# A change to a kernel

A Trainium2 kernel in Tile. Each change is traced through the code before it is run; then its result is given, and at the end why.

## The inputs

The reference program's inputs, by name, type and shape:

~~~text
x: float32 [4, 512, 288]
cond_1152: float32 [4, 288]
L0_cond_P: float32 [288, 64]
L0_cond_W: float32 [2016, 288]
L0_cond_b: float32 [2016]
L1_cond_W_qkv: float32 [288, 864]
L1_cond_b_qkv: float32 [864]
L1_cond_W_proj: float32 [288, 288]
L1_cond_b_proj: float32 [288]
L1_cond_W_fc1: float32 [288, 1152]
L1_cond_b_fc1: float32 [1152]
L1_cond_W_fc2: float32 [1152, 288]
L1_cond_b_fc2: float32 [288]
L1_cond_W_ada: float32 [288, 1728]
L1_cond_b_ada: float32 [1728]
L2_cond_w_qkv: float32 [288, 864]
L2_cond_b_qkv: float32 [864]
L2_cond_w_proj: float32 [288, 288]
L2_cond_b_proj: float32 [288]
L2_cond_qn_g: float32 [18]
L2_cond_qn_b: float32 [18]
L2_cond_kn_g: float32 [18]
L2_cond_kn_b: float32 [18]
L2_cond_w1: float32 [288, 1152]
L2_cond_b1: float32 [1152]
L2_cond_w2: float32 [1152, 288]
L2_cond_b2: float32 [288]
L2_cond_w_ada: float32 [288, 1728]
L2_cond_b_ada: float32 [1728]
L3_cond_w_adaln: float32 [288, 1728]
L3_cond_b_adaln: float32 [1728]
L3_cond_w_qkv: float32 [288, 864]
L3_cond_b_qkv: float32 [864]
L3_cond_w_proj: float32 [288, 288]
L3_cond_b_proj: float32 [288]
L3_cond_w_gate: float32 [288, 4]
L3_cond_w1: float32 [4, 288, 1152]
L3_cond_b1: float32 [4, 1152]
L3_cond_w2: float32 [4, 1152, 288]
L3_cond_b2: float32 [4, 288]
~~~

## The kernel

This version passes the check below. Parts that the changes do not touch are left out, as marked.

~~~python
import itertools
from contextlib import ExitStack
import concourse.bass as bass
import concourse.tile as tile
from concourse import mybir
from concourse._compat import with_exitstack
from concourse.masks import make_identity
F32 = mybir.dt.float32
U32 = mybir.dt.uint32
AF = mybir.ActivationFunctionType
ALU = mybir.AluOpType
AX = mybir.AxisListType
PSUM = bass.MemoryType.PSUM
B, T, C = 4, 512, 288
NT = 4
KC, KP = 3, 96
KW, TAIL, STRIPS = 2, 32, 3
H, HD, HS = 16, 18, 32
VS = HD + 1
NG = 4
HP = 7
QP = HP * HD
QK = 2 * C
NQ = -(-QK // QP)
NO = -(-C // QP)
LO = C - (NO - 1) * QP
FF = 1152
NF = FF // 128
NE = 4
D = 64
NSK = D * (D - 1) // 2
SQUARINGS = 16
ORDER = 10
SCALE = HD ** -0.5
TS = 256
TILES = (2 * B * T + NE * (TS - 1)) // TS
EARLY = 5
HI = B * T // 128
XW = KW * 128 + STRIPS * TAIL
DIAG = 1e-30
@with_exitstack
def cond_seq_kernel(ctx: ExitStack, tc: tile.TileContext, a: dict, out: bass.AP):
# ... lines 43 to 45 left out
        def __init__(self, engine):
            self.engine = engine
        def __getattr__(self, name):
            f = getattr(self.engine, name)
            def call(*args, **kw):
                ins = f(*args, **kw)
                return tc.keep_in_program_order(ins) if pinned[0] else ins
            return call
    vector, scalar = InOrder(nc.vector), InOrder(nc.scalar)
    matmul, transpose = InOrder(nc.tensor).matmul, InOrder(nc.tensor).transpose
    dma = nc.sync.dma_start
    ctx.enter_context(nc.allow_non_contiguous_dma(reason="small vectors and padded heads"))
    const = ctx.enter_context(tc.tile_pool(name="const", bufs=1))
    wattn = ctx.enter_context(tc.tile_pool(name="wattn", bufs=2))
    wmlp = ctx.enter_context(tc.tile_pool(name="wmlp", bufs=1))
    work = ctx.enter_context(tc.tile_pool(name="work", bufs=2))
    mods = ctx.enter_context(tc.tile_pool(name="mods", bufs=1))
    ps = ctx.enter_context(tc.tile_pool(name="ps", bufs=2, space=PSUM))
    blocks = ctx.enter_context(ExitStack())
    fixed = blocks.enter_context(tc.tile_pool(name="fixed", bufs=1))
    def pmm(name):
        return ps.tile([128, 512], F32, tag="mm", name=name, bufs=3)
    def pbig(name):
        return ps.tile([128, 2, 512], F32, tag="big", name=name)
    def pacc(name):
        return ps.tile([128, 512], F32, tag="acc", name=name, bufs=1)
    def row(v):
        return v.rearrange("(o n) -> o n", o=1)
    hT = [const.tile([128, KW + 1, T], F32, name=f"hT{i}") for i in range(2)]
# ... lines 75 to 79 left out
    for b in range(B):
        xb = const.tile([128, NT, C], F32, name=f"x{b}")
        nc.scalar.dma_start(xb, a["x"][b].rearrange("(p j) c -> p j c", j=NT))
        x.append(xb)
    ident = const.tile([128, 128], F32, name="ident")
    make_identity(nc, ident)
    ones = const.tile([1, 128], F32, name="ones")
    nc.gpsimd.memset(ones, 1.0)
    eps6 = const.tile([128, 1], F32, name="eps6")
    nc.gpsimd.memset(eps6, 1e-6)
    eps5 = const.tile([128, 1], F32, name="eps5")
    nc.gpsimd.memset(eps5, 1e-5)
    varsel = const.tile([QP, HP, HD], F32, name="varsel")
# ... lines 93 to 98 left out
    scol = const.tile([QP, NQ], F32, name="scol")
# ... lines 100 to 102 left out
    def two_rows(t, c0, c1, w):
        return bass.AP(tensor=t.tensor, offset=t.offset + c0, ap=[[c1 - c0, 2], [t.ap[0][0], t.shape[0]], [1, w]])
    def kk(k):
        return KP + 1 if k == KC - 1 else KP
    def strip(i):
        return slice(i * TAIL, (i + 1) * TAIL)
    WA, WM = [], []
    def load(t, src):
        tc.keep_in_program_order(dma(t, src))
    def load_features(t, src):
        load(t[:, 0:KW, :], src[0:KW * 128].rearrange("(k p) n -> p k n", p=128))
        for i in range(STRIPS):
            load(t[strip(i), KW, :], src[KW * 128:])
    def load_attn(l, w_qkv, b_qkv, w_proj, b_proj):
        w_qkv, b_qkv, w_proj, b_proj = a[w_qkv], a[b_qkv], a[w_proj], a[b_proj]
        wqk = wattn.tile([128, KW + 1, QK], F32, tag="wqk", name=f"wqk{l}")
        load_features(wqk, w_qkv[:, 0:QK])
        wv = wattn.tile([128, KW + 1, C], F32, tag="wv", name=f"wv{l}")
        load_features(wv, w_qkv[:, QK:])
        brow = wattn.tile([1, QK], F32, tag="brow", name=f"brow{l}", bufs=1)
        load(brow, row(b_qkv[0:QK]))
        wp = wattn.tile([QP, NO, C], F32, tag="wp", name=f"wp{l}")
        nc.gpsimd.memset(wp[0:64, NO - 1, :], 0.0)
        bv = wattn.tile([QP, NO, 64], F32, tag="bv", name=f"bv{l}", bufs=1)
# ... lines 127 to 132 left out
    def to_columns(name, r):
        p = pmm(f"p_{name}")
        for m in range(NQ):
            w = min(QP, QK - m * QP)
            matmul(p[0:w, m:m + 1], r[:, m * QP:m * QP + w], ones[:, 0:1], start=True, stop=True)
        t = const.tile([QP, NQ], F32, name=name)
        nc.gpsimd.memset(t, 0.0)
        scalar.copy(t[:, 0:NQ - 1], p[0:QP, 0:NQ - 1])
        scalar.copy(t[0:w, NQ - 1:NQ], p[0:w, NQ - 1:NQ])
        return t
    def center_heads(l):
        wqk, brow = WA[l][0], WA[l][3]
        parts = wqk[:, 0:KW, :], wqk[0:STRIPS * TAIL, KW:, :]
        for i, t in enumerate([w.rearrange("p k (h d) -> p (k h) d", d=HD) for w in parts]
                              + [brow.rearrange("p (h d) -> p h d", d=HD)]):
            m = wattn.tile([t.shape[0], t.shape[1], 1], F32, tag=f"wmean{i}", name=f"wmean{i}", bufs=1)
            nc.vector.tensor_reduce(m, t, AX.X, ALU.add)
            nc.gpsimd.tensor_scalar_mul(m, m, -1.0 / HD)
            nc.gpsimd.tensor_add(t, t, m.to_broadcast(list(t.shape)))
    def projection_bias(l):
        wqk, wv, wp, brow, bv = WA[l]
        p = pmm(f"p_bv{l}")
        for m in range(NO):
            r = slice(0, QP if m < NO - 1 else LO)
            matmul(p[0:64, :C], bv[r, m, :], wp[r, m, :], start=(m == 0), stop=(m == NO - 1))
        vector.tensor_add(wp[0:64, NO - 1, :], wp[0:64, NO - 1, :], p[0:64, :C])
    def head_biases(l):
        QB[l] = to_columns(f"qkb{l}", WA[l][3])
        if l != 1:
            vector.tensor_mul(QB[l], QB[l], scol)
    QB = {}
    def load_mlp(l, w1, b1, w2, pool=None):
        w1, b1, w2 = (a[v] if isinstance(v, str) else v for v in (w1, b1, w2))
        pool = pool or wmlp
        t1 = pool.tile([128, KW + 1, FF], F32, tag="w1", name=f"w1_{l}")
        load_features(t1, w1)
        t4 = pool.tile([128, NF], F32, tag="b1", name=f"b1_{l}")
        load(t4, b1.rearrange("(f p) -> p f", p=128))
        t2 = pool.tile([128, NF, C], F32, tag="w2", name=f"w2_{l}")
        load(t2, w2.rearrange("(f p) n -> p f n", p=128))
        return t1, t2, t4
    EW = (KW + 1) * FF + NF * C + NF + C
    vw, mw = VS * H + HS - VS, 4 * HS
    store = [fixed.tile([128, max(EW, 2 * NG * T + NT * (vw + i * 2 * mw))], F32, name=f"store{i}") for i in range(2)]
    Q = [t[:, 0:NG * T].rearrange("p (g t) -> p g t", t=T) for t in store]
    K = [t[:, NG * T:2 * NG * T].rearrange("p (g t) -> p g t", t=T) for t in store]
    VW = [t[:, 2 * NG * T:2 * NG * T + NT * vw].rearrange("p (j n) -> p j n", n=vw) for t in store]
    V = [t[:, :, 0:VS * H].rearrange("p j (h r) -> p j h r", r=VS) for t in VW]
    ms = 2 * NG * T + NT * vw
    M = [store[1][:, ms + i * NT * mw:ms + (i + 1) * NT * mw].rearrange("p (j h r) -> p j h r", h=4, r=HS) for i in range(2)]
    rb = fixed.tile([QP, NO, T], F32, name="rb")
    oc = fixed.tile([QP, NO, T], F32, name="oc")
    rows = ctx.enter_context(tc.tile_pool(name="rows", bufs=1, space=bass.MemoryType.DRAM))
    zero_row = rows.tile([4, NG * T], F32, name="zero_row")
    one_row = rows.tile([4, NG * T], F32, name="one_row")
    etab = rows.tile([NE * 128, EW], F32, name="etab")
    xtab = rows.tile([B * T, XW + C], F32, name="xtab")
    mrow = rows.tile([3, B, C], F32, name="mrow")
# ... lines 191 to 210 left out
    scT = const.tile([KP + 1, KC, B], F32, name="scT")
# ... lines 212 to 217 left out
    gtab = rows.tile([6 * B, C], F32, name="gtab")
    btab = rows.tile([2, B, C], F32, name="btab")
    md = mods.tile([128, C], F32, name="md")
    nc.gpsimd.memset(md, 0.0)
    was = {}
    def load_ada(n):
        w, bias = (("L1_cond_W_ada", "L1_cond_b_ada"), ("L2_cond_w_ada", "L2_cond_b_ada"),
                   ("L3_cond_w_adaln", "L3_cond_b_adaln"))[n // 2]
        wa = was[n] = borrow(n % 2, f"wa{n}", KP + 1, 3 * KC * C).rearrange("p (k n) -> p k n", k=KC)
        cols = slice(n % 2 * 3 * C, (n % 2 + 1) * 3 * C)
        load(wa[0:KP], a[w][:, cols].rearrange("(k p) n -> p k n", p=KP))
        load(wa[KP:KP + 1, KC - 1, :], row(a[bias][cols]))
    def borrow(i, name, p, n):
        shape, tag = (([128, KW + 1, FF], "w1"), ([128, NF, C], "w2"))[i]
        t = wmlp.tile(shape, F32, tag=tag, name=name)
        return t.rearrange("p k n -> p (k n)")[0:p, 0:n]
    def modulations(ns):
        for n in ns:
            l, half = divmod(n, 2)
            if half == 0:
                mt = mts[l] = const.tile([128, 4, KW + 1, B], F32, name=f"modT{l}")
                nc.gpsimd.memset(mt, 0.0)
            gr = mods.tile([B, C], F32, tag="gr", name=f"gr{n}")
            p = pmm(f"p_mod{n}")
            for k in range(KC):
                for s in range(3):
                    matmul(p[s * 32:s * 32 + B, :C], scT[0:kk(k), k, :],
                           was[n][0:kk(k), k, s * C:(s + 1) * C], start=(k == 0), stop=(k == KC - 1))
                yield 0.5
            for s in range(2):
                q = (2 * half + s) * 32
                scalar.copy(md[q:q + B], p[s * 32:s * 32 + B, :C])
            scalar.copy(gr, p[64:64 + B, :C])
            dma(gtab[n * B:(n + 1) * B], gr)
            if half and l < 2:
                br = mods.tile([B, C], F32, tag="br", name=f"br{l}")
                load(br, row(a[("L1_cond_b_fc2", "L2_cond_b2")[l]]).to_broadcast([B, C]))
                nc.gpsimd.tensor_mul(br, br, gr)
                dma(btab[l], br)
            if n == 5:
                dma(mrow.rearrange("s b c -> (s b) c")[0:B], md[64:64 + B])
                dma(mrow.rearrange("s b c -> (s b) c")[B:2 * B], md[96:96 + B])
                dma(mrow.rearrange("s b c -> (s b) c")[2 * B:], gr)
            if n + 2 < 6:
                load_ada(n + 2)
            if half:
                pt = pmm(f"p_modT{l}")
                for k in range(KW + 1):
                    w = 128 if k < KW else TAIL
                    transpose(pt[:w, k * 128:(k + 1) * 128], md[:, k * 128:k * 128 + w], ident)
                    for i in range(1 if k < KW else STRIPS):
                        scalar.copy(mts[l][i * TAIL:i * TAIL + w, :, k, :],
                                    pt[:w, k * 128:(k + 1) * 128].rearrange("p (s r) -> p s r", r=32)[:, :, :B])
                for s in (1, 3):
                    nc.gpsimd.tensor_scalar_add(mts[l][:, s], mts[l][:, s], 1.0)
                modT.append(mts[l])
                yield 0.6
    mts = {}
    def preload():
        tc.keep_in_program_order(nc.scalar.preload_act_table_set("natural_log_exp_and_others"))
    def to_featT(dst, b, src, scale, bias, strips):
        for k in range(KW + 1):
            p = pmm(f"p_t{b}_{k}")
            w = 128 if k < KW else TAIL
            for j in range(NT):
                transpose(p[:w, j * 128:(j + 1) * 128], src[j][:, k * 128:k * 128 + w], ident)
            for i in range(1 if k < KW else strips):
                r = slice(i * TAIL, i * TAIL + w)
                scalar.activation(dst[r, k, :], p[:w, :], AF.Identity, bias=bias[r, k, b:b + 1], scale=scale[r, k, b:b + 1])
            yield
    with tc.tile_pool(name="l0", bufs=1) as l0, tc.tile_pool(name="l0w", bufs=2) as l0w, \
            tc.tile_pool(name="scratch", bufs=1, space=bass.MemoryType.DRAM) as scratch:
        X = l0.tile([D, 2 * D], F32, name="X")
        At = l0.tile([D, C], F32, name="At")
        Wt = l0.tile([D, D], F32, name="Wt")
# ... lines 293 to 302 left out
        minus = l0.tile([D, D], F32, name="minus")
# ... lines 304 to 306 left out
        Fm = l0.tile([D, D], F32, name="Fm")
        Nm = l0.tile([D, D], F32, name="Nm")
        Rh = l0.tile([D, D], F32, name="Rh")
        Hs = l0.tile([D, D], F32, name="Hs")
        def to_all(name, i, src):
            p = pbig(name)[:D, 0, :src.shape[-1]]
            matmul(p, ident[:D, i:i + 1].to_broadcast([D, D]), src, start=True, stop=True)
            return p
        def gram_step(i):
            bc = to_all(f"g_bc{i}", i, X[:, i:i + D + 1])
            rn = l0w.tile([D, 1], F32, tag="rn", name=f"rn{i}")
            vector.reciprocal(rn, bc[:, 0:1])
            vector.scalar_tensor_tensor(Fm[:, i:i + 1], X[:, i:i + 1], rn, minus[:, i:i + 1], ALU.mult, ALU.mult)
            vector.scalar_tensor_tensor(X[:, i + 1:i + D + 1], bc[:, 1:], Fm[:, i:i + 1],
                                        X[:, i + 1:i + D + 1], ALU.mult, ALU.add)
            scalar.activation(Nm[:, i:i + 1], bc[:, 0:1], AF.Sqrt, scale=0.25)
            nc.gpsimd.tensor_mul(Rh[:, i:i + 1], Fm[:, i:i + 1], Nm[:, i:i + 1])
        def sign_step(i, bc):
            h = Hs[:, i:i + 1]
            vector.tensor_scalar(h, bc[:, 0:1], 0.0, 0.5, ALU.is_lt, ALU.subtract)
            if i == D - 1:
                return
            st = l0w.tile([D, 4], F32, tag="st", name=f"st{i}")
            den, rec, num, c = (st[:, n:n + 1] for n in range(4))
            vector.tensor_scalar(den, bc[:, 0:1], h, Nm[:, i:i + 1], ALU.mult, ALU.subtract)
            vector.scalar_tensor_tensor(num, Wt[:, i:i + 1], h, Rh[:, i:i + 1], ALU.mult, ALU.add)
            vector.reciprocal(rec, den)
            vector.scalar_tensor_tensor(c, num, rec, minus[:, i:i + 1], ALU.mult, ALU.mult)
            vector.scalar_tensor_tensor(Wt[:, i + 1:], bc[:, 1:], c, Wt[:, i + 1:], ALU.mult, ALU.add)
        def skew_and_exp():
            WT = [borrow(0, "WT0", KP, NSK + 1), borrow(1, "WT1", KP, NSK + 1),
                  l0.tile([KP + 1, NSK + 1], F32, name="WT2")]
# ... lines 339 to 343 left out
            for g in range(4):
                wr = l0w.tile([126, 4, C], F32, tag="wr", name=f"wr{g}")
# ... lines 346 to 366 left out
            vs = l0.tile([128, 504], F32, name="vs")
            vd = scratch.tile([B, NSK + 8], F32, name="vd")
# ... lines 369 to 372 left out
            up = l0.tile([D, B, D], F32, name="up")
# ... lines 374 to 391 left out
            S = l0.tile([128, 4, D], F32, name="S")
# ... lines 393 to 400 left out
            def products(name, left, right):
                p = pacc(name)
                for m in range(4):
                    for h in range(2):
                        r = slice(h * D, (h + 1) * D)
                        matmul(p[r, m * D:(m + 1) * D], left[r, (m + 2) % 4, :], right[r, m, :],
                                         start=True, stop=True)
                return p[:, :4 * D]
            E = S
            for n in range(ORDER, 1, -1):
                p = products(f"p_ser{n}", S, E)
                E = l0w.tile([128, 4, D], F32, tag="E", name=f"ser{n}")
# ... lines 413 to 415 left out
            for n in range(SQUARINGS):
                p = products(f"p_sq{n}", E, E)
                E2 = l0w.tile([128, 4, D], F32, tag="E", name=f"sq{n}")
# ... lines 419 to 422 left out
                E = E2
            Eb = l0.tile([D, B, D], F32, name="Eb")
# ... lines 425 to 430 left out
        QT = mods.tile([D, C], F32, name="QT")
        def project_P():
            for n in range(2):
                xT = []
                for b in (2 * n, 2 * n + 1):
                    t = wattn.tile([128, KW + 1, QK], F32, tag="wqk", name=f"xT{b}")
# ... lines 437 to 455 left out
        def first_modulations():
            while column[0] < 41:
                yield
            for _ in modulations(range(2)):
                yield
                yield
# ... lines 462 to 486 left out
        dg = l0.tile([D, 2], F32, name="dg")
        norm, sign4 = dg[:, 0:1], dg[:, 1:2]
        junk = l0.tile([D, D], F32, name="junk")
        pt = pmm("p_E")
        transpose(pt[:D, :D], X[:, D:], ident[:D, :D])
        Em = l0.tile([D, D], F32, name="Em")
# ... lines 493 to 502 left out
    def rotate(n):
        ts = []
        for h in range(2):
            p = pmm(f"p_RU{2 * n + h}")
            matmul(p[:D, :C], Es[:, 2 * n + h, :], QT, start=True, stop=True)
            t = work.tile([128, C], F32, tag="gated", name=f"RU{2 * n + h}", bufs=3)
            scalar.mul(t[:D], p[:D, :C], rnorm)
            ts.append(t)
        yield 0.6
        e = work.tile([128, C], F32, tag="gate", name=f"EU{n}")
        p = pmm(f"p_EU{n}")
        for h in range(2):
            matmul(p[h * D:(h + 1) * D, :C], XD, ts[h][:D], start=True, stop=True)
        scalar.copy(e, p[:, :C])
        yield 0.6
        for j in range(NT):
            ps = pmm(f"p_xr{2 * n}_{j}"), pacc(f"p_xr{2 * n + 1}_{j}")
            for h in range(2):
                r = slice(h * D, (h + 1) * D)
                matmul(ps[h][:, :C], zP[r, n, j * 128:(j + 1) * 128], e[r], start=True, stop=True)
            for h in range(2):
                xb = x[2 * n + h][:, j, :]
                vector.tensor_add(xb, ps[h][:, :C], xb)
            yield 0.6
    NB, LOOK = 3 * B, 10
    def normalize(l, part, b, after=None):
        xn = []
        mv = work.tile([128, NT, 2], F32, tag="mv", name=f"mv{l}_{part}_{b}")
        for j in range(NT):
            while after is not None and (after, j) not in done:
                yield False
            s6 = work.tile([128, 6], F32, tag="s6", name=f"s6_{l}_{part}_{b}_{j}", bufs=4)
            vector.bn_stats(s6, x[b][:, j, :])
            vector.bn_aggr(mv[:, j, :], s6)
            yield True
        r = work.tile([128, 2, NT], F32, tag="rstd", name=f"rstd{l}_{part}_{b}")
        y, t, var = r[:, 0, :], r[:, 1, :], mv[:, :, 1]
        scalar.activation(y, var, AF.Ln, bias=eps6)
        scalar.activation(y, y, AF.Exp, scale=-0.5)
        yield True
        vector.scalar_tensor_tensor(t, var, 1e-6, y, ALU.add, ALU.mult)
        vector.tensor_mul(t, t, y)
        vector.tensor_scalar(t, t, -0.5, 1.5, ALU.mult, ALU.add)
        vector.tensor_mul(y, y, t)
        yield True
        for j in range(NT):
            t = work.tile([128, C], F32, tag="xn", name=f"xn{l}_{part}_{b}_{j}", bufs=8)
            vector.tensor_scalar(t, x[b][:, j, :], mv[:, j, 0:1], y[:, j:j + 1], ALU.subtract, ALU.mult)
            xn.append(t)
            yield True
        XN[l, part, b] = xn
    XN, done = {}, set()
    def layernorm(l, part, b, dst, norm):
        for _ in norm:
            pass
        for _ in to_featT(dst, b, XN.pop((l, part, b)), modT[l][:, 2 * part + 1], modT[l][:, 2 * part], 2 + part):
            yield 0.6
    def load_gates(n):
        l, b = divmod(n, B)
        GT[n] = []
        for part in range(2 if l < 2 else 1):
            t = work.tile([128, C], F32, tag="gate", name=f"gate{l}_{part}_{b}")
            r = (2 * l + part) * B + b
            load(t, gtab[r:r + 1].to_broadcast([128, C]))
            GT[n].append(t)
        if l < 2:
            t = work.tile([128, C], F32, tag="gb", name=f"gb{l}_{b}", bufs=1)
            load(t, btab[l, b:b + 1].to_broadcast([128, C]))
            GT[n].append(t)
    GT = {}
    def add_gated(l, part, b, j, src, g):
        t = work.tile([128, C], F32, tag="gated", name=f"gated{l}_{part}_{b}_{j}", bufs=3)
        vector.tensor_mul(t, src, g)
        nc.gpsimd.tensor_add(x[b][:, j, :], x[b][:, j, :], t)
    def hidden(pool, tag, bufs, l, b, h, w1, b1, func, between=lambda: None):
        gs = []
        for f0 in range(0, NF, 3):
# ... lines 580 to 587 left out
            for i in range(3):
                f = f0 + i
                if f % 2 == 0:
                    t = pool.tile([128, 2, T], F32, tag=tag, name=f"hid{l}_{b}_{f}", bufs=bufs)
# ... lines 592 to 596 left out
    def mlp_out(l, b, j, gs, w2):
        p = pmm(f"p_y{l}_{b}_{j}")
        for f in range(NF):
            matmul(p[:, :C], gs[f][:, j * 128:(j + 1) * 128], w2[:, f, :], start=(f == 0), stop=(f == NF - 1))
        return p[:, :C]
    def gather(t, tab, i):
        tc.keep_in_program_order(nc.gpsimd.indirect_dma_start(t, None, tab, bass.IndirectOffsetOnAxis(ap=i, axis=0)))
    def gather_weights(t):
        gather(store[t % 2][:, 0:EW], etab, widx[:, t:t + 1])
    def expert_tile(w):
        t1, t2, t3, t4 = 0, (KW + 1) * FF, (KW + 1) * FF + NF * C, (KW + 1) * FF + NF * C + NF
        return (w[:, t1:t2].rearrange("p (k n) -> p k n", n=FF), w[:, t2:t3].rearrange("p (f c) -> p f c", c=C),
                w[:, t3:t4], w[:, t4:t4 + C])
    def fill_table(part):
        e, part = divmod(part, 2)
        t1, t2, t3, t4 = expert_tile(etab[e * 128:(e + 1) * 128])
        w1 = a["L3_cond_w1"][e]
        if part == 0:
            for k in range(KW):
                load(t1[:, k], w1[k * 128:(k + 1) * 128])
            for i in range(128 // TAIL):
                load(t1[strip(i), KW], w1[KW * 128:])
        else:
            load(t2, a["L3_cond_w2"][e].rearrange("(f p) c -> p f c", p=128))
            load(t3, a["L3_cond_b1"][e].rearrange("(f p) -> p f", p=128))
            load(t4, row(a["L3_cond_b2"][e]).to_broadcast([128, C]))
    def wide(t, shape):
        return t.to_broadcast(shape)
    R = {}
    def prepare_routes():
        arena, at = borrow(0, "arena", 128, (KW + 1) * FF), [0]
        def tl(name, *dims):
            n = 1
            for d in dims:
                n *= d
            t = arena[:, at[0]:at[0] + n]
            at[0] += n
            names = [f"d{i}" for i in range(len(dims))]
            if len(dims) > 1:
                t = t.rearrange(f"p ({' '.join(names)}) -> p {' '.join(names)}", **{k: d for k, d in zip(names[1:], dims[1:])})
            R[name] = t
            return t
        def iota(t, base, pattern, mult):
            nc.gpsimd.iota(t, pattern=pattern, base=base, channel_multiplier=mult, allow_small_or_imprecise_dtypes=True)
# ... lines 641 to 677 left out
        tl("full", NE)
        nc.gpsimd.memset(tl("count", B * NT + 1, NE)[:, 0:1], 0.0)
        tl("table", 128)
        for name, dims in (("mods", (2, C)), ("gt", (NT, NE, NE)), ("gte", (NT, NE, NE)), ("lg", (NT, NE)),
                           ("rank", (NT, NE)), ("m", (NT, NE)), ("mx", (NT, 1)), ("pos", (NT * NE,)),
                           ("above", (NT * NE, HI + 1)), ("lo", (NT * NE,)), ("hw", (NT * NE, 2, HI))):
            tl(name, *dims)
        for b in range(B):
            load(xtab[b * T:(b + 1) * T, XW:], mrow[2, b:b + 1].to_broadcast([T, C]))
    def load_mods(b):
        for i in range(2):
            load(R["mods"][:, i], mrow[i, b:b + 1].to_broadcast([128, C]))
        nc.gpsimd.tensor_scalar_add(R["mods"][:, 1], R["mods"][:, 1], 1.0)
    def route(b):
        l, n16, h = 2, NT * NE, hT[1]
        held = pacc if b >= 2 else pmm
        xn = XN.pop((l, 1, b))
        shift, scale = R["mods"][:, 0], R["mods"][:, 1]
        for j in range(NT):
            vector.tensor_mul(xn[j], xn[j], scale)
            (nc.gpsimd if b < B - 1 else vector).tensor_add(xn[j], xn[j], shift)
            rows_j = xtab[b * T:(b + 1) * T].rearrange("(p j) c -> p j c", j=NT)[:, j]
            dma(rows_j[:, 0:C], xn[j])
            dma(rows_j[:, C:XW].rearrange("p (i t) -> p i t", t=TAIL),
                wide(xn[j][:, C - TAIL:].rearrange("p (o t) -> p o t", o=1), [128, STRIPS - 1, TAIL]))
            yield 0.6 if j < NT - 1 else 1.2
        for k in range(KW + 1):
            p = pmm(f"p_r{b}_{k}")
            w = 128 if k < KW else TAIL
            for j in range(NT):
                transpose(p[:w, j * 128:(j + 1) * 128], xn[j][:, k * 128:k * 128 + w], ident)
            scalar.copy(h[:w, k], p[:w])
            yield 0.8 if k < KW else 1.0
        load(out[b].rearrange("(p j) c -> p j c", j=NT), x[b])
        p = held(f"p_logit{b}")
        for j in range(NT):
# ... lines 714 to 719 left out
        lg, rank, m, gt, ge, mx = (R[n] for n in ("lg", "rank", "m", "gt", "gte", "mx"))
# ... lines 721 to 782 left out
    def place(late):
# ... lines 784 to 786 left out
        small = work.tile([128, C], F32, tag="xn", name=f"places{late}", bufs=8)
# ... lines 788 to 824 left out
        vector.tensor_scalar(t2, t0, float(HI), None, ALU.add)
        vector.scalar_tensor_tensor(t1, mine[:, 2:3], 2.0, R["room" if late else "high"], ALU.mult, ALU.is_le)
        vector.scalar_tensor_tensor(t0, t1, 1000.0, t0, ALU.mult, ALU.add)
        vector.scalar_tensor_tensor(t1, mine[:, 1:2], 2.0, R["high"], ALU.mult, ALU.is_gt)
        vector.scalar_tensor_tensor(t0, t1, 1000.0, t0, ALU.mult, ALU.add)
        sel = work.tile([128, C], F32, tag="xn", name=f"sel{late}", bufs=8)[:, 0:3 * ns].rearrange("p (s n) -> p s n", n=ns)
        for i, (t, w) in enumerate(((t0, "isid"), (t0, "isw"), (t2, "isid3"))):
            vector.tensor_scalar(sel[:, i], iota128[:, 0:ns], t, R[w], ALU.is_equal, ALU.mult)
        if late:
            vector.tensor_add(sel[:, 0], sel[:, 0], sel[:, 2])
        yield 1.2
        p = held(f"p_sel{late}")
        matmul(p[:, 0:2 * ns], R["table"], sel[:, 0:2].rearrange("p s n -> p (s n)"), start=True, stop=True)
        vector.tensor_tensor(past, wide(iota128[:, 0:nt].rearrange("p (t o) -> p t o", o=1), [128, nt, NE - 1]),
                             wide(base[:, 1:].rearrange("p (o e) -> p o e", o=1), [128, nt, NE - 1]), ALU.is_ge)
        vector.tensor_reduce(et.rearrange("p (t o) -> p t o", o=1), past, AX.X, ALU.add)
        vector.tensor_scalar(et, et, 128.0, R["part"], ALU.mult, ALU.add)
        t = EARLY if late else 0
        vector.tensor_scalar(widx[:, t:t + nt], et, 0.25, None, ALU.add)
        yield 1.2
        vector.tensor_scalar(idx[:, 2 * t:2 * t + ns], p[:, 0:ns], 0.25, None, ALU.add)
        scalar.copy(wt[:, 2 * t:2 * t + ns], p[:, ns:2 * ns])
        yield 0.3
    idx = const.tile([128, 2 * TILES], U32, name="idx")
    wt = const.tile([128, 2 * TILES], F32, name="wt")
    widx = const.tile([128, TILES], U32, name="widx")
    scratch = ctx.enter_context(tc.tile_pool(name="sums", bufs=2, space=bass.MemoryType.DRAM))
    with tc.tile_pool(name="attn", bufs=2) as at:
        gains = []
        def head_norms():
            for n, name in enumerate(("n_g", "n_b")):
                r = at.tile([1, 2, HD], F32, tag="r18", name=f"r{name}")
                for s, w in enumerate(("L2_cond_q", "L2_cond_k")):
                    load(r[:, s, :], row(a[w + name]))
                nc.gpsimd.tensor_scalar_mul(r[:, 0, :], r[:, 0, :], SCALE)
                t = at.tile([128, 2, T], F32, tag="e", name=f"rr{name}", bufs=6)[0:1].rearrange("p s n -> p (s n)")[:, 0:QK]
                for s in range(2):
                    nc.gpsimd.tensor_copy(t[:, s * C:(s + 1) * C].rearrange("p (h d) -> p h d", d=HD),
                                          r[:, s:s + 1, :].to_broadcast([1, H, HD]))
                gains.append(to_columns(f"q{name}", t))
        def project(n, norm):
            l, b = divmod(n, B)
            wqk, wv = WA[l][:2]
            h = hT[0]
            yield from layernorm(l, 0, b, h, norm)
            qd = scratch.tile([2 * H, HD, T], F32, tag="qd", name=f"qd{n}")
            flat = qd.rearrange("h d t -> (h d) t")
            def qk_job(m):
# ... lines 873 to 875 left out
                def evict():
                    bias = QB[l][0:w, m:m + 1]
                    t = at.tile([QP, T], F32, tag="stage", name=f"stage{n}_{m}", bufs=3)[0:w]
                    if l != 1:
                        scalar.activation(t, p[0:w], AF.Identity, bias=bias, scale=scol[0:w, m:m + 1])
                    else:
                        tmp = at.tile([128, 2, T], F32, tag="e", name=f"tmp{n}_{m}", bufs=6)
                        sq, rs = tmp[0:w, 0, :], tmp[0:w, 1, :]
                        scalar.activation(sq, p[0:w], AF.Square, bias=bias)
                        vector.tensor_scalar(t, p[0:w], bias, None, ALU.add)
                        yield 0.0
                        pv = pmm(f"p_var{n}_{m}")
                        matmul(pv[0:w], varsel.rearrange("p h d -> p (h d)")[0:w, 0:w], sq, start=True, stop=True)
                        scalar.activation(rs, pv[0:w], AF.Ln, bias=eps5[0:w])
                        scalar.activation(rs, rs, AF.Exp, scale=-0.5)
                        yield 0.86
                        vector.scalar_tensor_tensor(t, t, gains[0][0:w, m:m + 1], rs, ALU.mult, ALU.mult)
                        nc.gpsimd.tensor_scalar(t, t, gains[1][0:w, m:m + 1], None, ALU.add)
                    dma(flat[cols], t)
                return p[0:w], 0.86, lambda k, r: (wqk[r, k, cols], h[r, k, :]), evict
            def v_job(j):
                p = pmm(f"p_v{n}_{j}")
                def evict():
                    vector.tensor_copy(V[n % 2][:, j, :, 0:HD], p[:, :C].rearrange("p (h d) -> p h d", d=HD))
                    yield from ()
                return p[:, :C], 0.49, lambda k, r: (h[r, k, j * 128:(j + 1) * 128], wv[r, k, :]), evict
            jobs = [(qk_job, m) for m in range(NQ)] + [(v_job, j) for j in range(NT)]
            for i in range(0, len(jobs), 2):
                pair = []
                for job, arg in jobs[i:i + 2]:
                    p, cost, operands, evict = job(arg)
                    for k in range(KW):
                        matmul(p, *operands(k, slice(0, 128)), start=(k == 0), stop=False)
                        yield cost
                    pair.append((p, operands, evict))
                for q, (p, operands, evict) in enumerate(pair):
                    matmul(p, *operands(KW, strip(q)), start=False, stop=True)
                later = [e for e in [evict() for p, operands, evict in pair] if next(e, None) is not None]
                yield 0.95
                for e in later:
                    yield from e
                if i <= NQ - 1 < i + 2:
                    src = qd.rearrange("(s g i) d t -> s i d g t", s=2, i=4)
                    for s, t in enumerate((Q[n % 2], K[n % 2])):
                        for q in range(4):
                            dma(t[q * HS:q * HS + HD], src[s, q])
                    for q in range(4):
                        dma(Q[n % 2][q * HS + HD:q * HS + VS], zero_row[q:q + 1].rearrange("a (g t) -> a g t", t=T))
                    there.add(n)
                    yield None
        def maxima(G, step):
            n, g = divmod(G, NG)
            j, hp = divmod(step, 2)
            p = pbig(f"p_s{G}_{step}")
            for i in range(2):
                r = slice((2 * hp + i) * HS, (2 * hp + i + 1) * HS)
                matmul(p[:, i, :], Q[n % 2][r, g, j * 128:(j + 1) * 128], K[n % 2][r, g, :], start=True, stop=True)
            vector.tensor_reduce(M[G % 2][:, j, 2 * hp:2 * hp + 2, HD:HD + 1], p, AX.X, ALU.max)
        def take_maxima(G):
            n, g = divmod(G, NG)
            p = pmm(f"p_m{G}")
            for j in range(NT):
                transpose(p[:, j * 128:(j + 1) * 128], M[G % 2][:, j].rearrange("p h r -> p (h r)"), ident)
            vector.tensor_sub(Q[n % 2][:, g, :], Q[n % 2][:, g, :], p)
        def weigh(G, step):
            n, g = divmod(G, NG)
            c, hp = step // 2, 1 - step % 2
            p = pbig(f"p_st{G}_{step}")
            for i in range(2):
                r = slice((2 * hp + i) * HS, (2 * hp + i + 1) * HS)
                matmul(p[:, i, :], K[n % 2][r, g, c * 128:(c + 1) * 128], Q[n % 2][r, g, :], start=True, stop=True)
            e = at.tile([128, 2, T], F32, tag="e", name=f"e{G}_{step}", bufs=6)
            scalar.activation(e, p, AF.Exp)
            return e
        def sum_values(G, po, c, es):
            n, g = divmod(G, NG)
            for h in range(4):
                v = (4 * g + h) * VS
                matmul(po[h * HS:(h + 1) * HS, :], VW[n % 2][:, c, v:v + HS], es[1 - h // 2][:, h % 2, :],
                                 start=(c == 0), stop=(c == NT - 1))
        def invert(n):
            sd, od = S.pop(n)
            r = fixed.tile([128, 64], F32, tag="sums", name=f"sums{n}")
# ... lines 959 to 964 left out
            rd = scratch.tile([H, T], F32, tag="rd", name=f"rd{n}")
            dma(rd.rearrange("h (q c) -> (h q) c", c=64), r)
            rd2 = scratch.tile([H, HD, T], F32, tag="rd2", name=f"rd2{n}")
# ... lines 968 to 990 left out
        def mlp(n):
            l, b = divmod(n, B)
            w1, w2, b1 = WM[l]
            gt, gb = GT.pop(n)[1:]
            for j in range(NT):
                vector.tensor_add(x[b][:, j, :], gb, x[b][:, j, :])
            gs = hidden(at, "e", 6, l, b, hT[1], w1, b1, (AF.Gelu_apprx_tanh, AF.Gelu)[l], give_values)
            preload()
            for j in range(NT):
                add_gated(l, 1, b, j, mlp_out(l, b, j, gs, w2), gt)
        def attend(n, fill, total, norms):
            left = 0.0
            for step in range(8 * NG):
                g, s = divmod(step, 8)
                G = NG * n + g
                ahead, mstep = divmod(8 * G + s + LOOK, 8)
                if ahead < NG * NB:
                    while ahead // NG not in there:
                        next(fill)
                    maxima(ahead, mstep)
                E.append(weigh(G, s))
                if s == 8 - 2 and G + 1 < NG * NB:
                    take_maxima(G + 1)
                if s % 2 == 0:
                    give_values()
                left += total / (8 * NG) + (0.5 if s % 2 else -0.5)
                next(norms, None)
                while left > 0:
                    cost = next(fill, "end")
                    if cost == "end":
                        break
                    left -= cost or 0.0
                if s % 2:
                    ready.append((G, s // 2))
            for _ in fill:
                pass
            for _ in norms:
                pass
        def give_values():
# ... lines 1030 to 1036 left out
            if c == NT - 1:
                t = at.tile([128, T], F32, tag="o", name=f"o{G}", bufs=3)
                scalar.copy(t, PO[0])
                n, g = divmod(G, NG)
                if g == 0:
                    S[n] = (scratch.tile([H, T], F32, tag="sd", name=f"sd{n}"),
                            scratch.tile([H, HD, T], F32, tag="od", name=f"od{n}"))
                dma(S[n][0][4 * g:4 * g + 4, :], t.rearrange("(h r) c -> h r c", r=HS)[:, HD])
                for h in range(4):
                    dma(S[n][1][4 * g + h], t[h * HS:h * HS + HD])
        def at_steps(gen, order):
            for c in order:
                if c == "I":
                    next(gen, None)
                yield c == "I"
        def first_ready(gens):
            while gens:
                for g in list(gens):
                    did = next(g, None)
                    if did:
                        break
                    if did is None:
                        gens.remove(g)
                yield
        def until_none(gen):
            for cost in gen:
                if cost is None:
                    return
                yield cost
        def routed(norm, b):
            load_mods(b)
            for _ in norm:
                pass
            yield from route(b)
        first = [hT[0].rearrange("p k t -> p (k t)")[:, h * (XW + C):(h + 1) * (XW + C)] for h in range(2)]
        E, ready, PO, S, there, norms = [], [], [None], {}, set(), {}
        for _ in rotate(0):
            pass
# ... lines 1075 to 1093 left out
        for n in range(NB):
# ... lines 1095 to 1100 left out
            if n == 2 or n == B + 2:
                if l == 0:
                    center_heads(1)
            if n + 1 < NB:
                new = project(n + 1, norm)
                fill.append(until_none(new))
                total += 15.3 + (4.5 if (n + 1) // B == 1 else 0.0)
            if n:
                load_gates(n - 1)
                inverse = invert(n - 1)
                side.append(at_steps(inverse, "..I..I.....III"))
                fill.append(finish(n - 1, inverse))
                total += 6.4
            if n + 1 < NB:
                fill.append(new)
                total += 5.7
            if n and last[0] < 2:
                norm2 = normalize(last[0], 1, last[1], n - 1)
                side.append(norm2)
                fill.append(layernorm(last[0], 1, last[1], hT[1], norm2))
                total += 1.8
            if n == NB - 3:
                prepare_routes()
            for r in {NB - 2: (0, 1), NB - 1: (2,)}.get(n, ()):
                norms[r] = normalize(2, 1, r, 2 * B + r)
                side.append(norms[r])
            if n == NB - 2:
                fill.append(routed(norms[0], 0))
                total += 18.0
            if n == NB - 1:
                fill = [routed(norms[1], 1), fill[0], place(0)]
                total += 22.0
            if n == 0:
                fill.append(modulations(range(2, 6)))
                total += 7.2
                projection_bias(0)
            if n + 2 < NB:
                norm = normalize((n + 2) // B, 0, (n + 2) % B)
                side.append(norm)
            if 2 <= n < 2 + 2 * NE:
                fill_table(n - 2)
            attend(n, itertools.chain(*fill), total, first_ready(side))
            if n == NB - 1:
                for h in range(2):
                    gather(first[h], xtab[0:2 * T], idx[:, h:h + 1])
                gather_weights(0)
                load_mods(B - 2)
            if n == 2 or n == B + 2:
                projection_bias(l + 1)
                head_biases(l + 1)
# ... lines 1151 to 1158 left out
        give_values()
        load_gates(NB - 1)
        last_inverse = invert(NB - 1)
        next(last_inverse)
        last_finish = finish(NB - 1, last_inverse)
    with tc.tile_pool(name="moe", bufs=1) as pool, tc.tile_pool(name="moe2", bufs=2) as pool2:
        out_rows = out.rearrange("b t c -> (b t) c")
        def slot(gen):
            for cost in gen:
                if cost >= 1.0:
                    return True
        def rest():
            norm = normalize(2, 1, B - 1, NB - 1)
            third = route(B - 2)
            for c in "BBIBBBIBBB":
                if c == "I":
                    next(last_inverse, None)
                else:
                    slot(third)
                    yield
            for _ in third:
                pass
            load_mods(B - 1)
            while slot(last_finish):
                next(norm, None)
                yield
            for _ in norm:
                pass
            yield
            for gen in (route(B - 1), place(1)):
                while slot(gen):
                    yield
        XG, HT = {}, {}
        def gather_tokens(t, hs=range(2)):
            for h in hs:
                g = XG[t, h] = pool2.tile([128, XW + C], F32, tag="xg", name=f"xg{t}_{h}", bufs=5)
                gather(g, xtab if t >= EARLY else xtab[0:2 * T], idx[:, 2 * t + h:2 * t + h + 1])
        def tokens_T(t):
            h = HT[t] = pool2.tile([128, KW + 1, TS], F32, tag="hTe", name=f"hTe{t}")
            p, q = pmm(f"p_te{t}"), pmm(f"p_tf{t}")
            for i in range(2):
                cols = slice(i * 128, (i + 1) * 128)
                for k in range(KW):
                    transpose(p[:, k * TS + i * 128:k * TS + (i + 1) * 128], XG[t, i][:, k * 128:(k + 1) * 128], ident)
                transpose(q[:XW - KW * 128, cols], XG[t, i][:, KW * 128:XW], ident)
            vector.tensor_copy(h[:, 0:KW].rearrange("p k n -> p (k n)"), p)
            scalar.copy(h[:XW - KW * 128, KW], q[:XW - KW * 128, :TS])
        def tile_pieces(t):
            w1, w2, b1, b2 = expert_tile(store[t % 2])
            h = HT.pop(t)
            g = pool2.tile([128, NF, TS], F32, tag="hid", name=f"hide{t}")
# ... lines 1210 to 1228 left out
            for i in range(2):
# ... lines 1230 to 1232 left out
                y = work.tile([128, C], F32, tag="gated", name=f"ye{t}_{i}", bufs=3)
                n = 2 * t + i
                vector.tensor_add(y, p[:, :C], b2)
                vector.scalar_tensor_tensor(y, y, wt[:, n:n + 1], XG.pop((t, i))[:, XW:], ALU.mult, ALU.mult)
                ys.append((y, n))
                if t + 2 < TILES and t + 2 != EARLY and i == 0:
                    gather_tokens(t + 2, [1])
                if i:
                    if t + 2 < TILES:
                        if t + 2 == EARLY:
                            for _ in others:
                                pass
                            gather_tokens(t + 2)
                        gather_weights(t + 2)
                    for y, n in ys:
                        tc.keep_in_program_order(nc.gpsimd.indirect_dma_start(
                            out_rows if t >= EARLY else out_rows[0:2 * T],
                            bass.IndirectOffsetOnAxis(ap=idx[:, n:n + 1], axis=0), y, None, compute_op=ALU.add))
                yield
        others = rest()
        for h in range(2):
            XG[0, h] = first[h]
        gather_tokens(1)
        gather_weights(1)
        next(others)
        tokens_T(0)
# ... lines 1259 to 1261 left out
_INS = ['x', 'cond_1152', 'L0_cond_P', 'L0_cond_W', 'L0_cond_b',
# ... lines 1263 to 1269 left out
_OUTS = [((4, 512, 288), 'float32')]
def kernel(**inputs):
# ... lines 1272 to 1278 left out
    for name in _INS:
        v = _np.ascontiguousarray(inputs[name])
        arrays[f"in_{name}_dram"] = v
        args[name] = nc.dram_tensor(f"in_{name}_dram", v.shape, _mybir.dt.from_np(v.dtype), kind="ExternalInput").ap()
    outs = []
    for i, (shape, dtype) in enumerate(_OUTS):
        dt = _mybir.dt.from_np(_np.dtype(dtype))
        outs.append(nc.dram_tensor(f"out_{i}_dram", shape, dt, kind="ExternalOutput").ap())
# ... lines 1287 to 1291 left out
~~~

## The check

Each version is built for the chip and then run in the instruction-level simulator with its race detector on. The run must end, and the outputs must be finite and agree with the reference within bounds. A version can fail by a data race, a semaphore race, a deadlock, NaN or inf, wrong values, a read of memory that it has not written, or a refusal by the build. The simulator fills memory that was never written with NaN and refuses most reads of bytes that still belong to an earlier tile. Tile gives a tile its slot at its first write; tiles of one tag take their slots in the order in which the code first writes them, while other ready work may be reordered; a deadlock over slots is found when the kernel is built.

## Change 1, to the kernel above

~~~diff
--- before.py
+++ after.py
@@ -255,8 +255,10 @@
                 nc.gpsimd.tensor_mul(br, br, gr)
                 dma(btab[l], br)
             if n == 5:
+                sr = mods.tile([B, C], F32, tag="br", name="sr")
+                scalar.activation(sr, p[32:32 + B, :C], AF.Copy, bias=1.0)
                 dma(mrow.rearrange("s b c -> (s b) c")[0:B], md[64:64 + B])
-                dma(mrow.rearrange("s b c -> (s b) c")[B:2 * B], md[96:96 + B])
+                dma(mrow.rearrange("s b c -> (s b) c")[B:2 * B], sr)
                 dma(mrow.rearrange("s b c -> (s b) c")[2 * B:], gr)
             if n + 2 < 6:
                 load_ada(n + 2)
@@ -678,7 +680,7 @@
         tl("full", NE)
         nc.gpsimd.memset(tl("count", B * NT + 1, NE)[:, 0:1], 0.0)
         tl("table", 128)
-        for name, dims in (("mods", (2, C)), ("gt", (NT, NE, NE)), ("gte", (NT, NE, NE)), ("lg", (NT, NE)),
+        for name, dims in (("mods", (2, 2, C)), ("gt", (NT, NE, NE)), ("gte", (NT, NE, NE)), ("lg", (NT, NE)),
                            ("rank", (NT, NE)), ("m", (NT, NE)), ("mx", (NT, 1)), ("pos", (NT * NE,)),
                            ("above", (NT * NE, HI + 1)), ("lo", (NT * NE,)), ("hw", (NT * NE, 2, HI))):
             tl(name, *dims)
@@ -686,13 +688,12 @@
             load(xtab[b * T:(b + 1) * T, XW:], mrow[2, b:b + 1].to_broadcast([T, C]))
     def load_mods(b):
         for i in range(2):
-            load(R["mods"][:, i], mrow[i, b:b + 1].to_broadcast([128, C]))
-        nc.gpsimd.tensor_scalar_add(R["mods"][:, 1], R["mods"][:, 1], 1.0)
+            load(R["mods"][:, b % 2, i], mrow[i, b:b + 1].to_broadcast([128, C]))
     def route(b):
         l, n16, h = 2, NT * NE, hT[1]
         held = pacc if b >= 2 else pmm
         xn = XN.pop((l, 1, b))
-        shift, scale = R["mods"][:, 0], R["mods"][:, 1]
+        shift, scale = R["mods"][:, b % 2, 0], R["mods"][:, b % 2, 1]
         for j in range(NT):
             vector.tensor_mul(xn[j], xn[j], scale)
             (nc.gpsimd if b < B - 1 else vector).tensor_add(xn[j], xn[j], shift)
@@ -844,7 +845,12 @@
         yield 1.2
         vector.tensor_scalar(idx[:, 2 * t:2 * t + ns], p[:, 0:ns], 0.25, None, ALU.add)
         scalar.copy(wt[:, 2 * t:2 * t + ns], p[:, ns:2 * ns])
+        if not late:
+            for h in range(2):
+                gather(first[h], xtab[0:2 * T], idx[:, h:h + 1])
+            gather_weights(0)
         yield 0.3
+    first = [hT[0].rearrange("p k t -> p (k t)")[:, h * (XW + C):(h + 1) * (XW + C)] for h in range(2)]
     idx = const.tile([128, 2 * TILES], U32, name="idx")
     wt = const.tile([128, 2 * TILES], F32, name="wt")
     widx = const.tile([128, TILES], U32, name="widx")
@@ -896,10 +902,12 @@
             def v_job(j):
                 p = pmm(f"p_v{n}_{j}")
                 def evict():
-                    vector.tensor_copy(V[n % 2][:, j, :, 0:HD], p[:, :C].rearrange("p (h d) -> p h d", d=HD))
+                    (scalar.copy if j % 2 else vector.tensor_copy)(
+                        V[n % 2][:, j, :, 0:HD], p[:, :C].rearrange("p (h d) -> p h d", d=HD))
                     yield from ()
                 return p[:, :C], 0.49, lambda k, r: (h[r, k, j * 128:(j + 1) * 128], wv[r, k, :]), evict
             jobs = [(qk_job, m) for m in range(NQ)] + [(v_job, j) for j in range(NT)]
+            later = []
             for i in range(0, len(jobs), 2):
                 pair = []
                 for job, arg in jobs[i:i + 2]:
@@ -908,12 +916,12 @@
                         matmul(p, *operands(k, slice(0, 128)), start=(k == 0), stop=False)
                         yield cost
                     pair.append((p, operands, evict))
+                for e in later:
+                    yield from e
                 for q, (p, operands, evict) in enumerate(pair):
                     matmul(p, *operands(KW, strip(q)), start=False, stop=True)
                 later = [e for e in [evict() for p, operands, evict in pair] if next(e, None) is not None]
                 yield 0.95
-                for e in later:
-                    yield from e
                 if i <= NQ - 1 < i + 2:
                     src = qd.rearrange("(s g i) d t -> s i d g t", s=2, i=4)
                     for s, t in enumerate((Q[n % 2], K[n % 2])):
@@ -1064,11 +1072,9 @@
                     return
                 yield cost
         def routed(norm, b):
-            load_mods(b)
             for _ in norm:
                 pass
             yield from route(b)
-        first = [hT[0].rearrange("p k t -> p (k t)")[:, h * (XW + C):(h + 1) * (XW + C)] for h in range(2)]
         E, ready, PO, S, there, norms = [], [], [None], {}, set(), {}
         for _ in rotate(0):
             pass
@@ -1121,6 +1127,8 @@
                 total += 1.8
             if n == NB - 3:
                 prepare_routes()
+                load_mods(0)
+                load_mods(1)
             for r in {NB - 2: (0, 1), NB - 1: (2,)}.get(n, ()):
                 norms[r] = normalize(2, 1, r, 2 * B + r)
                 side.append(norms[r])
@@ -1128,8 +1136,9 @@
                 fill.append(routed(norms[0], 0))
                 total += 18.0
             if n == NB - 1:
-                fill = [routed(norms[1], 1), fill[0], place(0)]
-                total += 22.0
+                fill = [routed(norms[1], 1), place(0), fill[0]]
+                load_mods(2)
+                total += 26.0
             if n == 0:
                 fill.append(modulations(range(2, 6)))
                 total += 7.2
@@ -1140,11 +1149,6 @@
             if 2 <= n < 2 + 2 * NE:
                 fill_table(n - 2)
             attend(n, itertools.chain(*fill), total, first_ready(side))
-            if n == NB - 1:
-                for h in range(2):
-                    gather(first[h], xtab[0:2 * T], idx[:, h:h + 1])
-                gather_weights(0)
-                load_mods(B - 2)
             if n == 2 or n == B + 2:
                 projection_bias(l + 1)
                 head_biases(l + 1)
@@ -1178,7 +1182,6 @@
                     yield
             for _ in third:
                 pass
-            load_mods(B - 1)
             while slot(last_finish):
                 next(norm, None)
                 yield
@@ -1249,6 +1252,7 @@
                             out_rows if t >= EARLY else out_rows[0:2 * T],
                             bass.IndirectOffsetOnAxis(ap=idx[:, n:n + 1], axis=0), y, None, compute_op=ALU.add))
                 yield
+        load_mods(B - 1)
         others = rest()
         for h in range(2):
             XG[0, h] = first[h]
~~~

### Trace

1. The hunks in order.
   - `modulations`, n == 5: new tile `sr` (pool mods, tag "br", [4, 288]) takes `p[32:36, :C]` + 1.0 on ScalarE and goes to `mrow` rows 4..7 in place of `md[96:100]`.
   - `prepare_routes`: "mods" grows from (2, C) to (2, 2, C) in the arena.
   - `load_mods`: writes half `b % 2` and drops the gpsimd +1. `route` reads the same half.
   - `place`: for `not late`, the gathers into `first` (hT[0]) and `gather_weights(0)` (store[0]) move in here. `first` is defined earlier.
   - `v_job.evict`: odd j copies on ScalarE.
   - `project`: the drain of `later` moves from the end of a trip to the next trip, before the strip matmuls. `later = []` is set before the loop.
   - `routed`: no load_mods. The old `first` is removed.
   - Main loop: load_mods(0), (1) at n == 9 and (2) at n == 11. The n == 11 fill order becomes route(1), place(0), fill[0]. The amount added to `total` is 26. The gathers after attend are removed.
   - `rest`: load_mods(3) moves to before `others = rest()`.

2. `sr`. With n = 5, half = 1, `q = (2 * half + s) * 32` gives 96 for s = 1, and its source is `p[s * 32:s * 32 + B]`, so p[32:36]. The new source is the same data. Is the operand legal? ScalarE reads PSUM in fp32 and writes SBUF, and the Trainium skill's ScalarE page gives `func(scale * in + bias)` with immediate bias. `scalar.copy(gr, p[64:64 + B, :C])` likewise moves from partition 64 to 0. Tag "br" has one slot, last used at n = 3 by `br`, whose last reader is `dma(btab[l], br)`, traced earlier. Closed by that line.

3. Who still wants scale without the 1? `mts[l][:, s]` gets its own +1 from `md`, which is not changed. `mrow[1]` is printed as read only in `load_mods`, whose +1 is gone. One addition remains on each path.

4. Arena room. The capacity is (KW+1)*FF = 3456 floats. Printed allocations after the change: 4 + 68 + 128 + 1152 + 64 + 64 + 16 + 16 + 16 + 4 + 16 + 272 + 16 + 512 = 2348. Remaining: 1108 for the allocations in lines 641 to 677, which are left out. The total cannot be formed, so this stays a small uncertainty.

5. Halves of mods. b = 0 goes to half 0 and b = 1 to half 1, both at n = 9, after `prepare_routes()` creates R["mods"]. route(0) runs in attend(10), and `for _ in fill: pass` empties it. load_mods(2) at n = 11 rewrites half 0, traced after route(0)'s reads, so the tracked write-after-read holds it. route(1) reads half 1 in attend(11). load_mods(3) rewrites half 1 after attend(11). route(2) in `rest` reads half 0 and route(3) half 1. All four match.

6. The moved gathers. Do they read before the data exist? The chain is route(1), place(0), finish(10). xtab rows 0..1023 come from route(0) and route(1), the gate columns from prepare_routes at n = 9, and etab from fill_table at n = 2..9. In place(0), `idx[:, 0:ns]` and `widx[:, 0:nt]` are written just before the gather. hT[0] was last read by project(11), exhausted in attend(10). `first` spans 2 * 640 = 1280 of 1536 columns.

7. store[0] under gather_weights(0): n = 11 uses store[1], and M lies in store[1] too. Are the last value sums of n = 10 still unissued when place(0) ends? `ready.append` happens on odd steps and `give_values()` on even ones, so the lag is a step or two, while route(1) alone spends several units first (three 0.6 plus 1.2 plus two 0.8 plus 1.0 among the printed yields) at about one per step. The body of `finish` is left out; the printed `rb` and `oc` are fixed buffers of `invert` and `finish`. No printed line reads store[0] later before the expert tiles.

8. norms[2] waits for (10, j) in `done`, now reached at the end of the fill. Could it spin? `for _ in norms` comes after `for _ in fill`, when finish(10) has ended. The xn tag has 8 slots; small and sel are short-lived and traced before the late norm tiles. No cycle appears.

9. `v_job`: ScalarE may read PSUM and write SBUF. Columns 0..17 of each 19-wide head are the same destination. Fine.

10. `project`. QP = 126, QK = 576, NQ = 5, with four v jobs: trips i = 0 (qk0, qk1), 2 (qk2, qk3), 4 (qk4, v0), 6 (v1, v2), 8 (v3). PSUM in a later trip: the two p of the pair are open while `p_var` takes the third mm slot, is read by `Ln`, and is freed. Pairs need two of three slots, so no slot cycle shows.

11. What does an evict hold back? For l != 1 the `if` branch has no yield: the first `next(e, None)` runs through `dma(flat[cols], t)` and ends, so `later` is empty. For l == 1 the first `next` stops at `yield 0.0`, before p_var, the scaling and `dma(flat[cols], t)`. So for n = 4..7 the qd write lives in the drained part.

12. Trips for n = 4 (l = 1, run in the fill of attend(3)).
    - i = 0: later = [qk0, qk1].
    - i = 2: these are drained after the first four matmuls, writing qd rows 0..251; later = [qk2, qk3].
    - i = 4: drains qk2, qk3 (rows 252..503), then the strip matmuls, then later = [qk4], stopped at `yield 0.0`. After `yield 0.95` comes `if i <= NQ - 1 < i + 2`, which is 4 <= 4 < 6, true. The line `dma(t[q * HS:q * HS + HD], src[s, q])` is traced now.
    - i = 6: only here does `yield from e` reach qk4's `dma(flat[cols], t)`.

13. Do those loads touch qk4's rows? `qd.rearrange("(s g i) d t -> s i d g t", s=2, i=4)`: s = 1, g = 3, i = 0..3 are heads 28..31, channels 28*18 = 504 to 575. m = 4 covers 504..575 exactly (w = 72). Each of the four K loads therefore reads one head nobody has written in qd4. Could Tile order the write first? The dependency follows trace order: the write comes later, so it becomes a write-after-read and waits behind the load. In the old code the drain stood above the `if`, closing this.

14. What are those bytes? The tag "qd" is in the scratch pool with `bufs=2`, and qd2 is an earlier tile of it, so rows 504..575 still carry qd2's data. The check refuses most reads of bytes that still belong to an earlier tile. Had they been fresh they would be NaN, still an unwritten read. This precedes any use of K in the matmuls.

15. Other losses? After i = 8 `later` holds only v evictions, which yield nothing, so no drain is lost. The single fault is the order at i = 4, repeated for n = 5, 6, 7.

16. Weighing: the mods halves, `sr` and the early gathers hold on the printed lines, with the arena sum unseen. The qd read in project(4) is certain on every schedule, since trace order fixes it. It should show as a read of another tile's leftover bytes. Wrong values would follow only if such a DRAM read were let through.

Verdict before the run: it reads memory that it has not written, or goes out of bounds (chance of passing: 3 in 100).

### Result

The version produced NaN or inf.

~~~text
NonfiniteError: qd4_4407 has 9216 nan elements, 25%
~~~

## Trying a fix

Steps 12 to 14 found this fault. The message's qd4 is their `qd` tile for n = 4. Its 9216 elements are one head, 18 × 512, and 25% of one four-head K load. The drain must precede those loads, inside the `if`, leaving the other trips deferred.

~~~diff
--- before.py
+++ after.py
@@ -924,4 +924,6 @@
                 yield 0.95
                 if i <= NQ - 1 < i + 2:
+                    for e in later:
+                        yield from e
                     src = qd.rearrange("(s g i) d t -> s i d g t", s=2, i=4)
                     for s, t in enumerate((Q[n % 2], K[n % 2])):
~~~

All five row blocks of `qd` are now written in the trace before any Q or K load, so the K loads wait for qk4's store. The next trip finds qk4's generator spent and yields nothing. At this drain both evictions have already read their PSUM tiles, so `p_var` finds a slot, as in the original order. What remains is a second fault behind this one: the early gathers, the reordered place(0) or the mods halves. Their traced dependencies look sound, so passing is likely. Chance of passing: 85 in 100.

The patched version passed the check.

The pass confirms that draining qk4's eviction before the Q and K loads is enough, and cures the fault; the patched version was not run on a chip. It gives up only the overlap of that drain with the next trip's first matmuls. Moving the load block behind the next trip's drain would be another place to mend. The early gathers and the "mods" halves passed along with it, but no run tested them alone.

## Why change 1 failed

The deciding rule comes from Tile's tracking: a dependency follows trace order, so a write traced after a load waits behind that load and cannot feed it. In the passing kernel the drain of `later` stood above the test `i <= NQ - 1 < i + 2`, and that put the last write first.

A chip would be harmed too (not run): nothing in the program puts the write first, so K would take whatever those DRAM bytes held.

The trace in hindsight. Steps 11 to 13 decided it and hold, but the predicted form of the failure was not right.

Step 14 is false in "rows 504..575 still carry qd2's data": the simulator reported NaN in `qd4` and showed no old values. Step 16 is false in "It should show as a read of another tile's leftover bytes" for the same reason. Step 15 is false in "`later` holds only v evictions": a v eviction ends at its first `next(e, None)`, so the filter leaves it out and `later` is empty; its conclusion that no drain is lost stands.

The arena sum of step 4 recounts to 2348, leaving 1108. Steps 4 and 7 rested partly on left-out lines. The patched version's pass settles the doubts over arena room, the moved gathers and the halves of "mods" for this check only.

To carry over. When draining of suspended eviction generators is moved to a later loop trip, check that every write inside them is still traced before the reads that need its bytes, above all at the trip where the last write and the read meet.
